# Generated low-rank map, top-two MoE, conditioning mixer and gated feed-forward blocks

A Trainium2 kernel in Tile, and a series of changes to it. Each change is traced through the code, then its result is given.

The kernel first decodes per-batch weights `u_sb` and `ub` from `mu_t` inside the block of a short-lived `setup` pool, then handles 4096 tokens in `NB` = 8 blocks of `TB` = 512. Each block loads its inputs by DMA and runs `conditioned`, `routing`, `experts`, `conditioning` and `feed_forward`, with matmuls and transposes on TensorE, activations on ScalarE and elementwise work on VectorE. PSUM is split into three `tp`, three `mm`, one `bc` and one `acc` slot, eight banks in all. All semaphores are generated: a tile of a tag gets its slot at its first write, after every access to the earlier tile in that slot. Per partition, with tiles padded to 32 bytes, `const` takes 78.5 KiB, `io` 16, `work` 64, `hid` 38 and `small` 2.6875, which is 199.1875 KiB of the roughly 208 KiB that the Trainium skill's page "SBUF — State Buffer" calls usable on trn2.

## The inputs

The reference program's inputs, by name, type and shape:

~~~text
x: float32 [128, 32, 128]
cond_512: float32 [128, 64]
itok_BxS_0_999: int32 [128, 32]
itok_BxS_0_4: int32 [128, 32]
cond_64: float32 [128, 64]
fside_Bx32_0: float32 [128, 32]
mask_BxS_ik0: int32 [128, 32]
L0_cond_W_dec: float32 [64, 3870]
L0_cond_b_dec: float32 [3870]
L0_cond_V: float32 [30, 128]
L0_ffn_Wg: float32 [8, 128]
L0_ffn_bg: float32 [8]
L0_ffn_W1: float32 [8, 256, 128]
L0_ffn_b1: float32 [8, 256]
L0_ffn_W2: float32 [8, 128, 256]
L0_ffn_b2: float32 [8, 128]
L1_cond_pw_g: float32 [125, 128]
L1_cond_pw_b: float32 [125, 128]
L1_cond_cp_g: float32 [5, 128]
L1_cond_cp_b: float32 [5, 128]
L1_cond_tm_g: float32 [5, 128]
L1_cond_tm_b: float32 [5, 128]
L1_cond_ms_g: float32 [3, 128]
L1_cond_ms_b: float32 [3, 128]
L1_cond_mem_W1: float32 [64, 128]
L1_cond_mem_b1: float32 [128]
L1_cond_mem_W2: float32 [128, 128]
L1_cond_mem_b2: float32 [128]
L1_cond_mem_g: float32 [128]
L1_cond_mem_be: float32 [128]
L1_cond_noi_W1: float32 [64, 128]
L1_cond_noi_b1: float32 [128]
L1_cond_noi_W2: float32 [128, 128]
L1_cond_noi_b2: float32 [128]
L1_cond_noi_g: float32 [128]
L1_cond_noi_be: float32 [128]
L1_cond_res_W1: float32 [32, 128]
L1_cond_res_b1: float32 [128]
L1_cond_res_W2: float32 [128, 128]
L1_cond_res_b2: float32 [128]
L1_cond_res_g: float32 [128]
L1_cond_res_be: float32 [128]
L1_cond_int_W1: float32 [768, 128]
L1_cond_int_b1: float32 [128]
L1_cond_int_W2: float32 [128, 128]
L1_cond_int_b2: float32 [128]
L1_cond_int_g: float32 [128]
L1_cond_int_be: float32 [128]
L1_cond_aw: float32 [6]
L1_ffn_w1_w: float32 [512, 128]
L1_ffn_w1_s: float32 [512]
L1_ffn_w2_w: float32 [512, 128]
L1_ffn_w2_s: float32 [512]
L1_ffn_h1_w: float32 [512, 512]
L1_ffn_h1_s: float32 [512]
L1_ffn_h2_w: float32 [512, 512]
L1_ffn_h2_s: float32 [512]
L1_ffn_w3_w: float32 [128, 512]
L1_ffn_w3_s: float32 [128]
~~~

## The kernel

This version passes the check below.

~~~python
from contextlib import ExitStack
import concourse.bass as bass
import concourse.tile as tile
from concourse import mybir
from concourse.masks import make_identity
from concourse._compat import with_exitstack
F32 = mybir.dt.float32
I32 = mybir.dt.int32
AF = mybir.ActivationFunctionType
ALU = mybir.AluOpType
AX = mybir.AxisListType
PSUM = bass.MemoryType.PSUM
P = 128
B, S, D = 128, 32, 128
NT = B * S
TB = 512
NB = NT // TB
NC = TB // P
BB = TB // S
KD = 30
MU = 64
E, H = 8, 256
NH = H // P
FF = 512
NF = FF // P
VPW = 125
EPS = 1e-5
MASKED = -3.0e38
MEM_B1, NOI_B1, RES_B1 = 0, 1, 2
MEM_G, NOI_G, RES_G = 3, 4, 5
MEM_BE, NOI_BE, RES_BE = 6, 7, 8
INT_B1, INT_G, INT_BE = 9, 10, 11
W3S = 12
W1S, W2S, H1S, H2S = 13, 17, 21, 25
MOE_B1 = 29
NVEC = MOE_B1 + E * NH
@with_exitstack
def adaln_ffn_kernel(ctx: ExitStack, tc: tile.TileContext, a, out: bass.AP):
    nc = tc.nc
    const = ctx.enter_context(tc.tile_pool(name="const", bufs=1))
    ps = ctx.enter_context(tc.tile_pool(name="ps", bufs=3, space=PSUM))
    def ps_tp(name):
        return ps.tile([P, TB], F32, tag="tp", name=name, bufs=3)
    def ps_mm(name):
        return ps.tile([P, TB], F32, tag="mm", name=name, bufs=3)
    def ps_bc(name):
        return ps.tile([P, TB], F32, tag="bc", name=name, bufs=1)
    def ps_acc(name):
        return ps.tile([P, TB], F32, tag="acc", name=name, bufs=1)
    def load(name, shape, src=None, eng=None, pool=const):
        t = pool.tile(list(shape), F32, tag=name, name=f"{name}_sb")
        (eng or nc.sync).dma_start(t, a[name] if src is None else src)
        return t
    mu_t = load("mu_t", [MU, B])
    u_sb = const.tile([D, B, KD], F32, tag="u", name="u_sb")
    ub = const.tile([KD, B], F32, tag="ub", name="ub")
    with tc.tile_pool(name="setup", bufs=1) as setup:
        w_dec = load("w_dec", [MU, KD, D + 1], pool=setup)
        b_dec = load("b_dec", [D, KD], eng=nc.scalar, pool=setup)
        b_dec_last = load("b_dec_last", [KD, 1], eng=nc.scalar, pool=setup)
        for k0 in range(0, KD, 4):
            n = min(4, KD - k0)
            pu = ps_mm(f"pu_{k0}")
            for k in range(n):
                nc.tensor.matmul(
                    pu[:, k * B : (k + 1) * B], w_dec[:, k0 + k, 0:D], mu_t, start=True, stop=True
                )
            nc.vector.tensor_tensor(
                u_sb[:, :, k0 : k0 + n].rearrange("p b k -> p k b"),
                pu[:, : n * B].rearrange("p (k b) -> p k b", k=n),
                b_dec[:, k0 : k0 + n].unsqueeze(2).to_broadcast([D, n, B]),
                ALU.add,
            )
        pub = ps_tp("pub")
        nc.tensor.matmul(pub[:KD, :B], w_dec[:, :, D], mu_t, start=True, stop=True)
        nc.vector.tensor_scalar(ub, pub[:KD, :B], b_dec_last, None, ALU.add)
    io = ctx.enter_context(tc.tile_pool(name="io", bufs=2))
    work = ctx.enter_context(tc.tile_pool(name="work", bufs=2))
    hid = ctx.enter_context(tc.tile_pool(name="hid", bufs=3))
    small = ctx.enter_context(tc.tile_pool(name="small", bufs=4))
    v_sb = load("v", [KD, D], eng=nc.scalar)
    vecs = load("vecs", [P, NVEC], eng=nc.scalar)
    wg_t = load("wg_t", [D, E], eng=nc.scalar)
    bg_bc = load("bg", [P, E], a["bg"].partition_broadcast(P), eng=nc.scalar)
    w1_t = load("moe_w1", [D, E, H])
    w2_t = load("moe_w2", [P, E, NH, D])
    b2_sb = load("moe_b2", [E, D], eng=nc.scalar)
    aw_bc = load("aw", [P, 6], a["aw"].partition_broadcast(P), eng=nc.scalar)
    int_w1 = load("int_w1", [P, 6, D], a["int_w1"].rearrange("(i p) j -> p i j", p=P))
    st_x = [
        mu_t,
        load("noi_x", [64, B], eng=nc.scalar),
        load("res_x", [32, B], eng=nc.scalar),
    ]
    st_w1 = [
        load("mem_w1", [64, D], eng=nc.scalar),
        load("noi_w1", [64, D], eng=nc.scalar),
        load("res_w1", [32, D], eng=nc.scalar),
    ]
    st_w2 = [load(n, [D, D]) for n in ("mem_w2", "noi_w2", "res_w2")]
    b2_rows = load("b2_rows", [1, 4 * D], eng=nc.scalar)
    tab_b = load("tab_b", [D, 3, 8], eng=nc.scalar)
    tab_g = load("tab_g", [8, 3 * D], eng=nc.scalar)
    tab_pw = load("tab_pw", [VPW, 2 * D])
    int_w2 = load("int_w2", [D, D])
    f_w1 = load("f_w1", [D, FF])
    f_w2 = load("f_w2", [D, FF])
    f_h1 = load("f_h1", [P, NF, FF], a["f_h1"].rearrange("(c p) o -> p c o", p=P))
    f_h2 = load("f_h2", [P, NF, FF], a["f_h2"].rearrange("(c p) o -> p c o", p=P))
    f_w3 = load("f_w3", [P, NF, D], a["f_w3"].rearrange("(c p) o -> p c o", p=P))
    row_of = load("row_of", [8, 1], eng=nc.scalar)
    ident = const.tile([P, P], F32, tag="ident", name="ident")
    make_identity(nc, ident)
    eps = const.tile([P, 1], F32, tag="eps", name="eps")
    nc.gpsimd.memset(eps, EPS)
    ones = const.tile([1, P], F32, tag="ones", name="ones")
    nc.gpsimd.memset(ones, 1.0)
    iota_p = const.tile([P, 1], F32, tag="iota_p", name="iota_p")
    nc.gpsimd.iota(iota_p, [[0, 1]], base=0, channel_multiplier=1, allow_small_or_imprecise_dtypes=True)
    iota_e = const.tile([P, 1, E], F32, tag="iota_e", name="iota_e")
    nc.gpsimd.iota(iota_e, [[0, 1], [1, E]], base=0, channel_multiplier=0, allow_small_or_imprecise_dtypes=True)
    pick = const.tile([E, E, P], F32, tag="pick", name="pick")
    nc.vector.tensor_copy(pick, ident[:E, :E].unsqueeze(2).to_broadcast([E, E, P]))
    def col(i):
        return vecs[:, i : i + 1]
    def layernorm(dst, src, n, name):
        st = small.tile([P, NC, 6], F32, tag="ln_st", name=f"st_{name}")
        mv = small.tile([P, NC, 2], F32, tag="ln_mv", name=f"mv_{name}")
        rs = small.tile([P, NC], F32, tag="ln_rs", name=f"rs_{name}")
        for c in range(n):
            nc.vector.bn_stats(st[:, c, :], src[:, c, :])
            nc.vector.bn_aggr(mv[:, c, :], st[:, c, :])
        nc.scalar.activation(rs[:, :n], mv[:, :n, 1], AF.Sqrt, bias=eps)
        nc.vector.reciprocal(rs[:, :n], rs[:, :n])
        for c in range(n):
            nc.vector.tensor_scalar(
                dst[:, c, :], src[:, c, :], mv[:, c, 0:1], rs[:, c : c + 1], ALU.subtract, ALU.mult
            )
    def transpose_tiles(src, name):
        pt = ps_tp(name)
        for c in range(NC):
            nc.tensor.transpose(pt[:, c * P : (c + 1) * P], src[:, c, :], ident)
        return pt
    batch_bias = const.tile([D, B], F32, tag="batch_bias", name="batch_bias")
    w_s = const.tile([P, 6, D], F32, tag="w_s", name="w_s")
    w_x = const.tile([P, D], F32, tag="w_x", name="w_x")
    bias8 = const.tile([8, D], F32, tag="bias8", name="bias8")
    def second_layer_weights():
        nmx = small.tile([P, 1], F32, tag="sm", name="nmx")
        nc.vector.tensor_reduce(nmx, aw_bc, AX.X, ALU.max, negate=True)
        ex = small.tile([P, 6], F32, tag="sm", name="ex")
        nc.scalar.activation(ex, aw_bc, AF.Exp, bias=nmx)
        rsum = small.tile([P, 1], F32, tag="sm", name="rsum")
        nc.vector.tensor_reduce(rsum, ex, AX.X, ALU.add)
        nc.vector.reciprocal(rsum, rsum)
        wsm = small.tile([P, 6], F32, tag="sm", name="wsm")
        nc.vector.tensor_scalar(wsm, ex, rsum, None, ALU.mult)
        for i in range(6):
            nc.vector.tensor_scalar(w_s[:, i, :], int_w1[:, i, :], wsm[:, i : i + 1], None, ALU.mult)
        nc.vector.tensor_tensor(w_x, w_s[:, 2, :], w_s[:, 3, :], ALU.add)
        nc.vector.tensor_tensor(w_x, w_x, w_s[:, 4, :], ALU.add)
        st_t = []
        for i, n in enumerate((64, 64, 32)):
            p1 = ps_tp(f"pst1_{i}")
            nc.tensor.matmul(p1[:, :B], st_w1[i][:n], st_x[i][:n], start=True, stop=True)
            act = work.tile([D, B], F32, tag="st_act", name=f"st_act_{i}")
            nc.scalar.activation(act, p1[:, :B], AF.Silu, bias=col(MEM_B1 + i))
            p2 = ps_tp(f"pst2_{i}")
            nc.tensor.matmul(p2[:, :D], act, st_w2[i], start=True, stop=False)
            nc.tensor.matmul(p2[:, :D], ones, b2_rows[:, i * D : (i + 1) * D], start=False, stop=True)
            hat = work.tile([B, 1, D], F32, tag="st_hat", name=f"st_hat_{i}")
            layernorm(hat, p2[:, :D].unsqueeze(1), 1, f"st_{i}")
            p3 = ps_tp(f"pst3_{i}")
            nc.tensor.transpose(p3[:, :B], hat[:, 0, :], ident)
            t = const.tile([D, B], F32, tag=f"st_t_{i}", name=f"st_t_{i}")
            nc.vector.tensor_scalar(t, p3[:, :B], col(MEM_G + i), col(MEM_BE + i), ALU.mult, ALU.add)
            st_t.append(t)
        pb = ps_tp("pbatch")
        for i in range(3):
            nc.tensor.matmul(pb[:, :B], w_s[:, 2 + i, :], st_t[i], start=(i == 0), stop=(i == 2))
        nc.vector.tensor_scalar(batch_bias, pb[:, :B], col(INT_B1), None, ALU.add)
        p8 = ps_tp("p8")
        for i, j in enumerate((0, 1, 5)):
            nc.tensor.matmul(p8[:8, :D], tab_b[:, i, :], w_s[:, j, :], start=(i == 0), stop=(i == 2))
        nc.vector.tensor_copy(bias8, p8[:8, :D])
    def block_in(i):
        x_t = io.tile([P, NC, D], F32, tag="x_t", name=f"x_t_{i}")
        nc.sync.dma_start(x_t, a["x"][i * TB : (i + 1) * TB, :].rearrange("(c p) d -> p c d", p=P))
        pid = io.tile([VPW, TB], I32, tag="pid", name=f"pid_{i}")
        nc.sync.dma_start(pid, a["pid"][:, i * TB : (i + 1) * TB].partition_broadcast(VPW))
        id8 = io.tile([8, TB], I32, tag="id8", name=f"id8_{i}")
        nc.sync.dma_start(id8[0:5, :], a["cid"][:, i * TB : (i + 1) * TB].partition_broadcast(5))
        nc.sync.dma_start(id8[5:8, :], a["mid"][:, i * TB : (i + 1) * TB].partition_broadcast(3))
        return x_t, pid, id8
    def conditioned(i, x_t):
        px = transpose_tiles(x_t, f"px_{i}")
        xT = work.tile([D, TB], F32, tag="xT", name=f"xT_{i}")
        nc.scalar.copy(xT, px)
        pz = ps_tp(f"pz_{i}")
        for j in range(BB):
            nc.tensor.matmul(
                pz[:KD, j * S : (j + 1) * S],
                u_sb[:, i * BB + j, :],
                xT[:, j * S : (j + 1) * S],
                start=True,
                stop=True,
            )
        zT = work.tile([KD, TB], F32, tag="zT", name=f"zT_{i}", bufs=1)
        nc.vector.tensor_tensor(
            zT.rearrange("p (b s) -> p b s", s=S),
            pz[:KD, :].rearrange("p (b s) -> p b s", s=S),
            ub[:, i * BB : (i + 1) * BB].unsqueeze(2).to_broadcast([KD, BB, S]),
            ALU.add,
        )
        py = ps_tp(f"py_{i}")
        nc.tensor.matmul(py, v_sb, zT, start=True, stop=True)
        yT = work.tile([D, TB], F32, tag="yT", name=f"yT_{i}")
        nc.scalar.copy(yT, py)
        return xT, yT
    def routing(i, yT):
        pg = ps_tp(f"pg_{i}")
        for c in range(NC):
            nc.tensor.matmul(
                pg[:, c * E : (c + 1) * E], yT[:, c * P : (c + 1) * P], wg_t, start=True, stop=True
            )
        def t8(name):
            return small.tile([P, NC, E], F32, tag=name, name=f"{name}_{i}", bufs=2)
        def t1(name):
            return small.tile([P, NC], F32, tag=name, name=f"{name}_{i}", bufs=2)
        def wide(t):
            return t.unsqueeze(2).to_broadcast([P, NC, E])
        ie = iota_e.to_broadcast([P, NC, E])
        g = t8("g")
        nc.vector.tensor_tensor(
            g,
            pg[:, : NC * E].rearrange("p (c e) -> p c e", e=E),
            bg_bc.unsqueeze(1).to_broadcast([P, NC, E]),
            ALU.add,
        )
        def first_best(src, name):
            m = t1(f"m_{name}")
            nc.vector.tensor_reduce(m, src, AX.X, ALU.max)
            at = t8(f"at_{name}")
            nc.vector.tensor_tensor(at, src, wide(m), ALU.is_equal)
            nc.vector.scalar_tensor_tensor(at, at, -float(E), ie, ALU.mult, ALU.add)
            lo = t1(f"lo_{name}")
            nc.vector.tensor_reduce(lo, at, AX.X, ALU.min)
            hot = t8(f"hot_{name}")
            nc.vector.tensor_tensor(hot, at, wide(lo), ALU.is_equal)
            return m, hot
        m1, hot1 = first_best(g, "a")
        g2 = t8("g2")
        nc.vector.scalar_tensor_tensor(g2, hot1, MASKED, g, ALU.mult, ALU.add)
        m2, hot2 = first_best(g2, "b")
        e2 = t1("e2")
        nc.vector.tensor_tensor(e2, m2, m1, ALU.subtract)
        nc.scalar.activation(e2, e2, AF.Exp)
        r = t1("r")
        nc.vector.tensor_scalar(r, e2, 1.0, None, ALU.add)
        nc.vector.reciprocal(r, r)
        w2 = t1("w2")
        nc.vector.tensor_tensor(w2, e2, r, ALU.mult)
        nc.vector.tensor_tensor(hot1, hot1, wide(r), ALU.mult)
        nc.vector.tensor_tensor(hot2, hot2, wide(w2), ALU.mult)
        nc.vector.tensor_tensor(hot1, hot1, hot2, ALU.add)
        pw = ps_tp(f"pwT_{i}")
        for c in range(NC):
            nc.tensor.transpose(pw[:E, c * P : (c + 1) * P], hot1[:, c, :], ident)
        wT = work.tile([E, TB], F32, tag="wT", name=f"wT_{i}")
        nc.vector.tensor_copy(wT, pw[:E, :])
        return wT
    def experts(i, xT, yT, wT):
        po = ps_acc(f"po_{i}")
        nc.tensor.matmul(po, b2_sb, wT, start=True, stop=False)
        for e in range(E):
            pbc = ps_bc(f"pbc_{i}_{e}")
            nc.tensor.matmul(pbc, pick[:, e, :], wT, start=True, stop=True)
            for h in range(NH):
                ph = ps_mm(f"ph_{i}_{e}_{h}")
                nc.tensor.matmul(ph, w1_t[:, e, h * P : (h + 1) * P], yT, start=True, stop=True)
                hs = hid.tile([P, TB], F32, tag="hs", name=f"hs_{i}_{e}_{h}")
                nc.scalar.activation(hs, ph, AF.Gelu, bias=col(MOE_B1 + e * NH + h))
                hw = hid.tile([P, TB], F32, tag="hw", name=f"hw_{i}_{e}_{h}", bufs=4)
                nc.vector.tensor_tensor(hw, hs, pbc, ALU.mult)
                nc.tensor.matmul(
                    po, w2_t[:, e, h, :], hw, start=False, stop=(e == E - 1 and h == NH - 1)
                )
        x1T = work.tile([D, TB], F32, tag="x1T", name=f"x1T_{i}")
        nc.vector.tensor_tensor(x1T, po, xT, ALU.add)
        return x1T
    def conditioning(i, x1T, pid, id8):
        oh = work.tile([VPW, TB], F32, tag="oh", name=f"oh_{i}")
        nc.vector.tensor_scalar(oh, pid, iota_p[:VPW], None, ALU.is_equal)
        oh8 = work.tile([8, TB], F32, tag="oh8", name=f"oh8_{i}", bufs=1)
        nc.vector.tensor_scalar(oh8, id8, row_of, None, ALU.is_equal)
        pt = ps_tp(f"px1_{i}")
        for c in range(NC):
            nc.tensor.transpose(pt[:, c * P : (c + 1) * P], x1T[:, c * P : (c + 1) * P], ident)
        xh = work.tile([P, NC, D], F32, tag="xh", name=f"xh_{i}")
        layernorm(xh, pt.rearrange("p (c d) -> p c d", d=D), NC, f"x_{i}")
        h1 = work.tile([P, NC, D], F32, tag="h1", name=f"h1_{i}")
        for c0 in range(0, NC, 2):
            pp = ps_tp(f"ppw_{i}_{c0}")
            for c in range(2):
                nc.tensor.matmul(
                    pp[:, c * 2 * D : (c + 1) * 2 * D],
                    oh[:, (c0 + c) * P : (c0 + c + 1) * P],
                    tab_pw,
                    start=True,
                    stop=True,
                )
            gb = pp.rearrange("p (c t d) -> p c t d", c=2, t=2)
            hh = h1[:, c0 : c0 + 2, :]
            nc.vector.tensor_tensor(hh, xh[:, c0 : c0 + 2, :], gb[:, :, 0, :], ALU.mult)
            nc.vector.tensor_tensor(hh, hh, gb[:, :, 1, :], ALU.add)
        layernorm(h1, h1, NC, f"h_{i}")
        def scaled(src, t, name):
            pg = ps_tp(f"pg8_{name}_{i}")
            nc.tensor.matmul(pg, tab_g[:, t * D : (t + 1) * D], oh8, start=True, stop=True)
            dst = work.tile([D, TB], F32, tag=f"sc_{name}", name=f"sc_{name}_{i}", bufs=1)
            nc.vector.tensor_tensor(dst, src, pg, ALU.mult)
            return dst
        pxh = transpose_tiles(xh, f"pxh_{i}")
        xhT = work.tile([D, TB], F32, tag="xhT", name=f"xhT_{i}")
        nc.scalar.copy(xhT, pxh)
        tT = scaled(xhT, 1, "t")
        sT = scaled(xhT, 2, "s")
        ph1 = transpose_tiles(h1, f"ph1_{i}")
        h1T = work.tile([D, TB], F32, tag="h1T", name=f"h1T_{i}")
        nc.scalar.copy(h1T, ph1)
        hT = scaled(h1T, 0, "h")
        pi = ps_tp(f"pi_{i}")
        nc.tensor.matmul(pi, bias8, oh8, start=True, stop=False)
        nc.tensor.matmul(pi, w_x, x1T, start=False, stop=False)
        nc.tensor.matmul(pi, w_s[:, 1, :], tT, start=False, stop=False)
        nc.tensor.matmul(pi, w_s[:, 5, :], sT, start=False, stop=False)
        nc.tensor.matmul(pi, w_s[:, 0, :], hT, start=False, stop=True)
        aT = work.tile([D, TB], F32, tag="aT", name=f"aT_{i}")
        nc.vector.tensor_tensor(
            aT.rearrange("p (b s) -> p b s", s=S),
            pi.rearrange("p (b s) -> p b s", s=S),
            batch_bias[:, i * BB : (i + 1) * BB].unsqueeze(2).to_broadcast([D, BB, S]),
            ALU.add,
        )
        nc.scalar.activation(aT, aT, AF.Silu)
        p2 = ps_tp(f"pi2_{i}")
        for c in range(NC):
            pc = p2[:, c * D : (c + 1) * D]
            nc.tensor.matmul(pc, aT[:, c * P : (c + 1) * P], int_w2, start=True, stop=False)
            nc.tensor.matmul(pc, ones, b2_rows[:, 3 * D : 4 * D], start=False, stop=True)
        ch = work.tile([P, NC, D], F32, tag="ch", name=f"ch_{i}")
        layernorm(ch, p2.rearrange("p (c d) -> p c d", d=D), NC, f"c_{i}")
        pc = transpose_tiles(ch, f"pc_{i}")
        cT = work.tile([D, TB], F32, tag="cT", name=f"cT_{i}")
        nc.vector.tensor_scalar(cT, pc, col(INT_G), col(INT_BE), ALU.mult, ALU.add)
        return cT
    def feed_forward(i, x1T, cT):
        def hidden(name):
            return [
                hid.tile([P, TB], F32, tag="ff", name=f"{name}_{i}_{f}", bufs=10) for f in range(NF)
            ]
        ga = hidden("ga")
        for f in range(NF):
            cols = slice(f * P, (f + 1) * P)
            p1 = ps_mm(f"pf1_{i}_{f}")
            nc.tensor.matmul(p1, f_w1[:, cols], cT, start=True, stop=True)
            p2 = ps_mm(f"pf2_{i}_{f}")
            nc.tensor.matmul(p2, f_w2[:, cols], cT, start=True, stop=True)
            sl = hid.tile([P, TB], F32, tag="sl", name=f"sl_{i}_{f}", bufs=2)
            nc.scalar.activation(sl, p1, AF.Silu, scale=col(W1S + f))
            nc.vector.scalar_tensor_tensor(ga[f], p2, col(W2S + f), sl, ALU.mult, ALU.mult)
        def layer(src, w, s, name):
            dst = hidden(name)
            for f in range(NF):
                ph = ps_mm(f"p{name}_{i}_{f}")
                for c in range(NF):
                    nc.tensor.matmul(
                        ph, w[:, c, f * P : (f + 1) * P], src[c], start=(c == 0), stop=(c == NF - 1)
                    )
                nc.scalar.activation(dst[f], ph, AF.Gelu, scale=col(s + f))
            return dst
        gb = layer(ga, f_h1, H1S, "gb")
        gc = layer(gb, f_h2, H2S, "gc")
        po = ps_mm(f"pf3_{i}")
        for c in range(NF):
            nc.tensor.matmul(po, f_w3[:, c, :], gc[c], start=(c == 0), stop=(c == NF - 1))
        oT = work.tile([D, TB], F32, tag="oT", name=f"oT_{i}")
        nc.vector.scalar_tensor_tensor(oT, po, col(W3S), x1T, ALU.mult, ALU.add)
        pt = ps_tp(f"pot_{i}")
        for c in range(NC):
            nc.tensor.transpose(pt[:, c * P : (c + 1) * P], oT[:, c * P : (c + 1) * P], ident)
        o = io.tile([P, NC, D], F32, tag="o", name=f"o_{i}")
        nc.vector.tensor_copy(o.rearrange("p c d -> p (c d)"), pt)
        nc.sync.dma_start(out[i * TB : (i + 1) * TB, :].rearrange("(c p) d -> p c d", p=P), o)
    for i in range(NB):
        x_t, pid, id8 = block_in(i)
        xT, yT = conditioned(i, x_t)
        wT = routing(i, yT)
        x1T = experts(i, xT, yT, wT)
        if i == 0:
            second_layer_weights()
        cT = conditioning(i, x1T, pid, id8)
        feed_forward(i, x1T, cT)
def _laid_out(**v):
    import numpy as np
    v = {k: np.asarray(x) for k, x in v.items()}
    c = {k[len("L1_cond_") :]: x for k, x in v.items() if k.startswith("L1_cond_")}
    f = {k[len("L1_ffn_") :]: x for k, x in v.items() if k.startswith("L1_ffn_")}
    m = {k[len("L0_ffn_") :]: x for k, x in v.items() if k.startswith("L0_ffn_")}
    def chunks(x):
        return x.reshape(-1, P).T
    b_dec = v["L0_cond_b_dec"]
    vecs = [c[n].reshape(P, 1) for n in ("mem_b1", "noi_b1", "res_b1", "mem_g", "noi_g", "res_g")]
    vecs += [c[n].reshape(P, 1) for n in ("mem_be", "noi_be", "res_be", "int_b1", "int_g", "int_be")]
    vecs += [f["w3_s"].reshape(P, 1)]
    vecs += [chunks(f[n]) for n in ("w1_s", "w2_s", "h1_s", "h2_s")]
    vecs += [chunks(m["b1"])]
    tab_g = np.zeros((8, 3 * D), np.float32)
    tab_g[0:5, 0:D] = c["cp_g"]
    tab_g[0:5, D : 2 * D] = c["tm_g"]
    tab_g[5:8, 2 * D : 3 * D] = c["ms_g"]
    tab_b = np.zeros((D, 3, 8), np.float32)
    tab_b[:, 0, 0:5] = c["cp_b"].T
    tab_b[:, 1, 0:5] = c["tm_b"].T
    tab_b[:, 2, 5:8] = c["ms_b"].T
    row_of = np.array([0, 1, 2, 3, 4, 0, 1, 2], np.float32).reshape(8, 1)
    arrays = {
        "x": v["x"].reshape(NT, D),
        "pid": v["itok_BxS_0_999"].reshape(1, NT),
        "cid": v["itok_BxS_0_4"].reshape(1, NT),
        "mid": v["mask_BxS_ik0"].reshape(1, NT),
        "mu_t": v["cond_512"].T,
        "noi_x": v["cond_64"].T,
        "res_x": v["fside_Bx32_0"].T,
        "w_dec": v["L0_cond_W_dec"].reshape(MU, D + 1, KD).transpose(0, 2, 1),
        "b_dec": b_dec[: D * KD].reshape(D, KD),
        "b_dec_last": b_dec[D * KD :].reshape(KD, 1),
        "v": v["L0_cond_V"],
        "wg_t": m["Wg"].T,
        "bg": m["bg"].reshape(1, E),
        "moe_w1": m["W1"].transpose(2, 0, 1),
        "moe_w2": m["W2"].reshape(E, D, NH, P).transpose(3, 0, 2, 1),
        "moe_b2": m["b2"],
        "vecs": np.concatenate(vecs, axis=1),
        "aw": c["aw"].reshape(1, 6),
        "int_w1": c["int_W1"],
        "int_w2": c["int_W2"],
        "mem_w1": c["mem_W1"],
        "noi_w1": c["noi_W1"],
        "res_w1": c["res_W1"],
        "mem_w2": c["mem_W2"],
        "noi_w2": c["noi_W2"],
        "res_w2": c["res_W2"],
        "b2_rows": np.concatenate([c[n] for n in ("mem_b2", "noi_b2", "res_b2", "int_b2")]).reshape(1, 4 * D),
        "tab_pw": np.concatenate([c["pw_g"], c["pw_b"]], axis=1),
        "tab_g": tab_g,
        "tab_b": tab_b,
        "row_of": row_of,
        "f_w1": f["w1_w"].T,
        "f_w2": f["w2_w"].T,
        "f_h1": f["h1_w"].T,
        "f_h2": f["h2_w"].T,
        "f_w3": f["w3_w"].T,
    }
    return {k: np.ascontiguousarray(x) for k, x in arrays.items()}
def kernel(**inputs):
    import concourse.bacc as _bacc
    import concourse.tile as _tile
    from concourse import mybir as _mybir
    from concourse.bass_utils import run_bass_kernel_spmd as _run
    nc = _bacc.Bacc("TRN2", target_bir_lowering=False, num_devices=1)
    arrays, args = {}, {}
    for name, x in _laid_out(**inputs).items():
        arrays[f"in_{name}_dram"] = x
        args[name] = nc.dram_tensor(
            f"in_{name}_dram", x.shape, _mybir.dt.from_np(x.dtype), kind="ExternalInput"
        ).ap()
    out = nc.dram_tensor("out_0_dram", (NT, D), F32, kind="ExternalOutput").ap()
    with _tile.TileContext(nc) as tc:
        adaln_ffn_kernel(tc, args, out)
    r = _run(nc, [arrays], core_ids=[0])
    return r.results[0]["out_0_dram"].reshape(B, S, D)
~~~

## The check

Each version is built for the chip and then run in the instruction-level simulator with its race detector on. The run must end, and the outputs must be finite and agree with the reference within bounds. A version can fail by a data race (a PSUM bank conflict among them), a semaphore race, a deadlock, NaN or inf, wrong values, a read of memory that it has not written, or a refusal by the build. The simulator fills memory that was never written with NaN and refuses most reads of bytes that still belong to an earlier tile. Tile gives a tile its slot at its first write; tiles of one tag take their slots in the order in which the code first writes them, while other ready work may be reordered; a deadlock over slots is found when the kernel is built.

## Change 1, to the kernel above

~~~diff
--- before.py
+++ after.py
@@ -356,9 +356,7 @@
         return cT
     def feed_forward(i, x1T, cT):
         def hidden(name):
-            return [
-                hid.tile([P, TB], F32, tag="ff", name=f"{name}_{i}_{f}", bufs=10) for f in range(NF)
-            ]
+            return hid.tile([P, NF, TB], F32, tag=name, name=f"{name}_{i}", bufs=2)
         ga = hidden("ga")
         for f in range(NF):
             cols = slice(f * P, (f + 1) * P)
~~~

The change makes `hidden` return one `[P, NF, TB]` tile, tagged by its own name with `bufs=2`, in place of a list of `NF` tiles sharing tag `ff` with `bufs=10`. Two things are to be checked: whether `ga[f]`, `dst[f]`, `src[c]` and `gc[c]` each select one `TB`-wide chunk on all `P` partitions, and whether the slots of `ga`, `gb` and `gc` fit in SBUF beside the other pools.

`hid.tile([P, NF, TB], ...)` puts 128 on axis 0, 4 on axis 1 and 512 on axis 2. Axis 0 is the partition axis, and a single index applies to it. On a list, `[f]` picks a whole `[128, 512]` tile; on this tile, `ga[f]` picks partition `f` and leaves `[4, 512]`, so the leading axis is now `NF` = 4. In `nc.vector.scalar_tensor_tensor(ga[f], p2, col(W2S + f), sl, ALU.mult, ALU.mult)` the operands `p2`, `col(W2S + f)` and `sl` all span 128 partitions. An elementwise instruction cannot write 128 lanes into an output of 4, so the build stops at this line with `i` = 0 and `f` = 0.

The slots are a second fault. Tags `ga`, `gb` and `gc` take 3 × 2 × 8 = 48 KiB where `ff` took 20, so `hid` grows from 38 to 66 KiB and the sum from 199.1875 to 227.1875 KiB, above 208. It is not met first: at the failing line `hidden("gb")` and `hidden("gc")` have not been called, so those tags do not exist yet.

Verdict: the build refuses it.

Result: the version was refused by the build.

~~~text
AssertionError: scalar_tensor_tensor partition size mismatch: AP[0] has 4 partitions, AP[1] has 128 partitions
  line 478, in kernel: adaln_ffn_kernel(tc, args, out)
  line 401, in adaln_ffn_kernel: feed_forward(i, x1T, cT)
  line 369, in feed_forward: nc.vector.scalar_tensor_tensor(ga[f], p2, col(W2S + f), sl, ALU.mult, ALU.mult)
~~~

## Change 2, to the kernel above

~~~diff
--- before.py
+++ after.py
@@ -141,6 +141,24 @@
         for c in range(NC):
             nc.tensor.transpose(pt[:, c * P : (c + 1) * P], src[:, c, :], ident)
         return pt
+    u_sb = const.tile([D, B, KD], F32, tag="u", name="u_sb")
+    for k0 in range(0, KD, 4):
+        n = min(4, KD - k0)
+        pu = ps_mm(f"pu_{k0}")
+        for k in range(n):
+            nc.tensor.matmul(
+                pu[:, k * B : (k + 1) * B], w_dec[:, k0 + k, 0:D], mu_t, start=True, stop=True
+            )
+        nc.vector.tensor_tensor(
+            u_sb[:, :, k0 : k0 + n].rearrange("p b k -> p k b"),
+            pu[:, : n * B].rearrange("p (k b) -> p k b", k=n),
+            b_dec[:, k0 : k0 + n].unsqueeze(2).to_broadcast([D, n, B]),
+            ALU.add,
+        )
+    pub = ps_tp("pub")
+    nc.tensor.matmul(pub[:KD, :B], w_dec[:, :, D], mu_t, start=True, stop=True)
+    ub = const.tile([KD, B], F32, tag="ub", name="ub")
+    nc.vector.tensor_scalar(ub, pub[:KD, :B], b_dec_last, None, ALU.add)
     batch_bias = const.tile([D, B], F32, tag="batch_bias", name="batch_bias")
     w_s = const.tile([P, 6, D], F32, tag="w_s", name="w_s")
     w_x = const.tile([P, D], F32, tag="w_x", name="w_x")
@@ -205,7 +223,7 @@
                 start=True,
                 stop=True,
             )
-        zT = work.tile([KD, TB], F32, tag="zT", name=f"zT_{i}", bufs=1)
+        zT = work.tile([KD, TB], F32, tag="zT", name=f"zT_{i}")
         nc.vector.tensor_tensor(
             zT.rearrange("p (b s) -> p b s", s=S),
             pz[:KD, :].rearrange("p (b s) -> p b s", s=S),
~~~

The change repeats the computation of `u_sb` and `ub` after `transpose_tiles`, outside the `setup` block, and gives `zT` the default two slots of `work`. Two things are to be checked: whether `w_dec`, `b_dec` and `b_dec_last` hold their loaded values when the repeated code reads them, and whether the single slots of tags `u` and `ub` can pass to the second tiles without a deadlock.

`w_dec`, `b_dec` and `b_dec_last` belong to `setup`, whose `with` block has ended when the repeated code reads them. Ending the block writes nothing; the bytes change only when a tile of a later pool is first written there. Between the block and the repeat stand loads, memsets, iotas and a copy into `const` tiles, and function definitions that are not yet called. No tile of `io`, `work`, `hid` or `small` is written. A tile's release depends on all its accessors in the traced program, so the repeated matmuls and adds hold the three tiles, and a later pool's tile is first written on those bytes after that release. The loaded values are still there.

The first `u` tile gets eight adds, `k0` = 0, 4, ..., 28, and the first `ub` one. Neither is read: `conditioned` runs later and sees the rebound names. Each slot is released by its own writes, which need nothing from the second tile, so no circle exists. The second `zT` slot adds 2 KiB, giving 201.1875 of 208 KiB.

Verdict: it passes the check.

Result: the version passed the check.

## Change 3, to the kernel above

~~~diff
--- before.py
+++ after.py
@@ -317,7 +317,7 @@
         def scaled(src, t, name):
             pg = ps_tp(f"pg8_{name}_{i}")
             nc.tensor.matmul(pg, tab_g[:, t * D : (t + 1) * D], oh8, start=True, stop=True)
-            dst = work.tile([D, TB], F32, tag=f"sc_{name}", name=f"sc_{name}_{i}", bufs=1)
+            dst = work.tile([D, TB], F32, tag=f"sc_{name}", name=f"sc_{name}_{i}")
             nc.vector.tensor_tensor(dst, src, pg, ALU.mult)
             return dst
         pxh = transpose_tiles(xh, f"pxh_{i}")
~~~

The change drops `bufs=1` from `dst` in `scaled`, so tags `sc_t`, `sc_s` and `sc_h` each take the two slots of `work`. Two things are to be checked: whether the three added `[D, TB]` slots fit in SBUF with every other pool, and whether each slot is rewritten only after the `pi` matmul that reads its earlier tile has finished.

`dst` is `[D, TB]` in F32, so a slot is 512 × 4 = 2048 bytes per partition. `scaled` is called with names `t`, `s` and `h`, which makes three tags; a second slot for each adds 6 KiB and takes `work` from 64 to 70 KiB. With `const` 78.5, `io` 16, `hid` 38 and `small` 2.6875, the sum is 205.1875 KiB, under the 208 KiB usable. The slots fit.

Each tag has eight tiles, one per block, over two slots, so the tile of block i+2 takes the slot of block i. A tile has two accessors: the multiply in `scaled`, and one `pi` matmul, with `tT`, `sT` or `hT` as its moving operand. The release waits for both, so the later multiply cannot write before that matmul has read.

Both accessors lie in block i. Their PSUM tiles `pg8_` and `pi` stand ahead of all `tp` tiles of later blocks in first-write order, and neither needs data from block i+2. The wait always ends, and the values reach `pi` intact.

Verdict: it passes the check.

Result: the version passed the check.

## Change 4, on top of change 3

~~~diff
--- before.py
+++ after.py
@@ -205,7 +205,7 @@
                 start=True,
                 stop=True,
             )
-        zT = work.tile([KD, TB], F32, tag="zT", name=f"zT_{i}", bufs=1)
+        zT = work.tile([KD, TB], F32, tag="zT", name=f"zT_{i}")
         nc.vector.tensor_tensor(
             zT.rearrange("p (b s) -> p b s", s=S),
             pz[:KD, :].rearrange("p (b s) -> p b s", s=S),
@@ -291,7 +291,7 @@
     def conditioning(i, x1T, pid, id8):
         oh = work.tile([VPW, TB], F32, tag="oh", name=f"oh_{i}")
         nc.vector.tensor_scalar(oh, pid, iota_p[:VPW], None, ALU.is_equal)
-        oh8 = work.tile([8, TB], F32, tag="oh8", name=f"oh8_{i}", bufs=1)
+        oh8 = work.tile([8, TB], F32, tag="oh8", name=f"oh8_{i}")
         nc.vector.tensor_scalar(oh8, id8, row_of, None, ALU.is_equal)
         pt = ps_tp(f"px1_{i}")
         for c in range(NC):
~~~

The change drops `bufs=1` from `zT` and `oh8`, so each takes the two slots of `work`, as the `sc_` tags already do. Two things are to be checked: whether each slot of `zT` and `oh8` is rewritten only after the matmuls reading its earlier tile, and whether the two added slots fit in the SBUF that the other tags and pools leave.

`zT` has one reader, `nc.tensor.matmul(py, v_sb, zT, start=True, stop=True)`. `oh8` has four: three matmuls in `scaled` and `nc.tensor.matmul(pi, bias8, oh8, start=True, stop=False)`. With two slots, the tile of block i+2 takes the slot of block i only after all these accesses, and they lie wholly in block i. Rewriting is ordered and closes no circle.

Each added slot is 512 × 4 = 2 KiB on every partition, although `oh8` uses only 8 of them and `zT` 30. `work` now holds thirteen ordinary 2 KiB tags with two slots, 52 KiB; `st_act` and `st_hat`, 2 KiB; the three `sc_` tags, 12 KiB; `zT` and `oh8`, 8 KiB: 74 KiB. `hid` has 19 slots of 2 KiB, 38; `io` has 16; `const` has 78.5. These sum to 206.5 KiB.

The Trainium skill, page "SBUF — State Buffer", leaves about 208 KiB usable on trn2. `small`, opened last, needs 2.6875 KiB and finds no more than 1.5. The build cannot place that pool.

Verdict: the build refuses it.

Result: the version was refused by the build.

~~~text
ValueError: Not enough space for pool "small" with 2.6875 kb per partition, max_allocated=0 in MemoryType.SB. There was 1.34375 kb per partition left
  Pool allocated at kernel.py:80
  line 480, in kernel: adaln_ffn_kernel(tc, args, out)
~~~

## Change 5, to the kernel above

~~~diff
--- before.py
+++ after.py
@@ -291,7 +291,7 @@
     def conditioning(i, x1T, pid, id8):
         oh = work.tile([VPW, TB], F32, tag="oh", name=f"oh_{i}")
         nc.vector.tensor_scalar(oh, pid, iota_p[:VPW], None, ALU.is_equal)
-        oh8 = work.tile([8, TB], F32, tag="oh8", name=f"oh8_{i}", bufs=1)
+        oh8 = work.tile([8, TB], F32, tag="oh8", name=f"oh8_{i}")
         nc.vector.tensor_scalar(oh8, id8, row_of, None, ALU.is_equal)
         pt = ps_tp(f"px1_{i}")
         for c in range(NC):
~~~

The change drops `bufs=1` from `oh8`, so its tag takes the two slots of the `work` pool. Two things are to be checked: whether SBUF has room for a second `[8, TB]` slot beside all the other pools, and whether a slot of `oh8` is rewritten only after the `scaled` and `bias8` matmuls of its earlier block have read it.

`oh8` is `[8, TB]` in F32; its slot reserves 512 × 4 = 2048 bytes on all 128 partitions, although only eight hold data. The second slot takes `work` from 64 to 66 KiB. Adding `const` 78.5, `io` 16, `hid` 38 and `small` 2.6875 gives 201.1875 KiB, inside the 208 KiB usable, so there is room.

One VectorE compare writes `oh8_{i}` from `id8` and `row_of`. Four matmuls read it: `scaled` with `t` = 1, 2 and 0, and `nc.tensor.matmul(pi, bias8, oh8, start=True, stop=False)`. Over eight blocks and two slots, the compare of block i+2 reuses the slot of block i, and its first write waits for the release, which depends on all five accessors.

These accessors need `tab_g`, `bias8` and the `tp` tiles `pg8_` and `pi` of block i. `bias8` is written once, in `second_layer_weights()`, called before the first `conditioning`. The `tp` tiles are first written ahead of those of later blocks. None of these accessors waits on block i+2, so the slot is always handed over after its last read.

Verdict: it passes the check.

Result: the version passed the check.

## Change 6, on top of change 2

~~~diff
--- before.py
+++ after.py
@@ -223,7 +223,7 @@
                 start=True,
                 stop=True,
             )
-        zT = work.tile([KD, TB], F32, tag="zT", name=f"zT_{i}")
+        zT = work.tile([KD, TB], F32, tag="zT", name=f"zT_{i}", bufs=1)
         nc.vector.tensor_tensor(
             zT.rearrange("p (b s) -> p b s", s=S),
             pz[:KD, :].rearrange("p (b s) -> p b s", s=S),
~~~

The change sets `zT` back to `bufs=1` and leaves the repeated computation of `u_sb` and `ub` after `transpose_tiles` in place. Two things are to be checked: whether the next block's write of `zT` can always wait for the `py` matmul without a deadlock, and whether `w_dec`, `b_dec` and `b_dec_last` hold their loaded values when the repeated code reads them.

With `bufs=1`, the add into `zT` of block i+1 waits for the two accessors of block i: its own add and `nc.tensor.matmul(py, v_sb, zT, start=True, stop=True)`. That add also reads `pz` of block i+1. Tag `tp` is first written in code order, so `py` of block i is written before `pz` of block i+1, and the matmul has its slot by then. It finds one among three, because the `pz` matmuls read `xT`, whose copy is the only reader of `px`; `px` is therefore free once `pz` is computed. The wait needs nothing from block i+1 and closes no circle.

The repeated code reads `w_dec` in 31 matmuls, `b_dec` in eight adds and `b_dec_last` in one. It stands after the `setup` block but ahead of the loop and of every call that writes a tile of `io`, `work`, `hid` or `small`; only `const` tiles are written in between. Releases depend on all traced accessors, so later pools take those bytes after these reads. The second `u_sb` and `ub` get correct values.

Verdict: it passes the check.

Result: the version passed the check.
